# A change to a kernel

A Trainium2 kernel in raw Bass. Each change is traced through the code before it is run; then its result is given, and at the end why.

## The inputs

From the reference program:

~~~python
kernel_name = 'mk_xattn_ffn_d4_seqx_r8_6072d8'
~~~

The reference program's inputs, by name, type and shape:

~~~text
x: float32 [4, 512, 128]
ctx_1024: float32 [4, 32, 128]
mask_B_ik0: int32 [4]
mask_Bx1xSxS2_bk1: bool [4, 1, 512, 32]
L0_xattn_Wq: float32 [128, 512]
L0_xattn_Wk: float32 [128, 512]
L0_xattn_Wv: float32 [128, 512]
L0_xattn_Wo: float32 [512, 128]
L0_xattn_bo: float32 [128]
L0_ffn_gate_w: float32 [8, 128]
L0_ffn_gate_b: float32 [8]
L0_ffn_expert_bias: float32 [8]
L0_ffn_w1: float32 [8, 128, 512]
L0_ffn_b1: float32 [8, 512]
L0_ffn_w2: float32 [8, 512, 128]
L0_ffn_b2: float32 [8, 128]
L1_xattn_Wq: float32 [128, 128]
L1_xattn_Wk: float32 [128, 128]
L1_xattn_Wv: float32 [128, 128]
L1_xattn_Wo: float32 [128, 128]
L1_ffn_gate: float32 [128, 16]
L1_ffn_W1: float32 [16, 128, 256]
L1_ffn_b1: float32 [16, 256]
L1_ffn_W2: float32 [16, 256, 128]
L1_ffn_b2: float32 [16, 128]
L2_xattn_Wq: float32 [128, 128]
L2_xattn_bq: float32 [128]
L2_xattn_Wk: float32 [128, 128]
L2_xattn_bk: float32 [128]
L2_xattn_Wv: float32 [128, 128]
L2_xattn_bv: float32 [128]
L2_xattn_Wo: float32 [128, 128]
L2_xattn_bo: float32 [128]
L2_ffn_fast_b: float32 [16, 16]
L2_ffn_w_fc: float32 [512, 128]
L2_ffn_w_proj: float32 [128, 512]
L2_ffn_u: float32 [512, 16]
L2_ffn_v: float32 [16, 128]
L2_ffn_gate: float32 []
L3_xattn_Wq: float32 [128, 128]
L3_xattn_Wk: float32 [128, 128]
L3_xattn_Wv: float32 [128, 128]
L3_xattn_Wo: float32 [128, 128]
L3_ffn_signatures_raw: float32 [64, 128]
L3_ffn_knot_values: float32 [8]
L3_ffn_temperature: float32 [1]
L3_ffn_compress_w1: float32 [128, 32]
L3_ffn_compress_b1: float32 [32]
L3_ffn_compress_w2: float32 [32, 2]
L3_ffn_compress_b2: float32 [2]
L3_ffn_spline_w1: float32 [64, 2, 16]
L3_ffn_spline_b1: float32 [64, 16]
L3_ffn_spline_w2: float32 [64, 16, 1]
L3_ffn_spline_b2: float32 [64, 1]
L3_ffn_directions: float32 [64, 128]
L3_ffn_norm_gamma: float32 [128]
L3_ffn_norm_beta: float32 [128]
L3_ffn_output_scale: float32 [1]
~~~

## The kernel

This version passes the check below. Parts that the changes do not touch are left out, as marked.

~~~python
from contextlib import ExitStack
import concourse.bass as bass
from concourse import mybir
F32 = mybir.dt.float32
F32R = mybir.dt.float32r
U8 = mybir.dt.uint8
I32 = mybir.dt.int32
ALU = mybir.AluOpType
ACT = mybir.ActivationFunctionType
AX_X = mybir.AxisListType.X
P = 128
B, S, D = 4, 512, 128
W = S // P
# ... lines 14 to 23 left out
KNOTS = 8
CL, TPC = 8, 8
NT = CL * TPC
T = B * W
# ... lines 28 to 33 left out
GRID = 16
TAB = 4 * GRID + 1 + D
COMP = 32
def build(nc, A, out):
    ctx = ExitStack()
    with ctx:
        def sb(name, cols, parts=P, dt=F32):
            return ctx.enter_context(nc.sbuf_tensor(name, [parts, cols], dt))
        def sem(name):
            return ctx.enter_context(nc.semaphore(name))
# ... lines 44 to 46 left out
        bank = [ctx.enter_context(nc.psum_tensor(f"bank{i}", [P, 512], F32)) for i in range(8)]
# ... lines 48 to 54 left out
        mhalf = sb("mhalf", 2 * W)
# ... lines 56 to 85 left out
        aB = {2: VW0, 4: VW0, 6: sb("aB6", B * 512)}
# ... lines 87 to 98 left out
        xnT_all = sb("xnT_all", B * S)
# ... lines 100 to 120 left out
        count = sb("count", 16)
# ... lines 122 to 134 left out
        wall = sb("wall", 2 * 4096)
# ... lines 136 to 152 left out
        raw = sb("raw", NT)
        sgq = sb("sgq", 2 * NT)
        rhs7 = sb("rhs7", CL + NT)
        csum = sb("csum", 2 * CL)
        cw1 = sb("cw1", COMP)
        cb1 = sb("cb1", 1, parts=COMP)
        cw2 = sb("cw2", 2, parts=COMP)
        cb2 = sb("cb2", 2)
        table = sb("table", TAB, parts=NT)
        knots = sb("knots", KNOTS)
        dknots = sb("dknots", KNOTS)
# ... lines 164 to 172 stand in the diff
        one7 = wall[:, T * NT:2 * T * NT]
        oneT7 = eT[0:NT, 0:2 * S]
        h7 = e_sb[0:COMP, 0:2 * S]
        comp7 = sb("comp7", T * 2)
        par7 = kB[:, 0:T * (TAB - D)]
        g7, g7b = (kB[:, T * (TAB - D) + i * T * GRID:T * (TAB - D) + (i + 1) * T * GRID] for i in range(2))
        mag7 = sb("mag7", T)
        y7 = h_sb[:, 0:B * S]
        xb7 = h_sb[:, B * S:2 * B * S]
# ... lines 182 to 188 left out
        s_c7 = sem("s_c7")
# ... lines 190 to 194 left out
        s_var = sem("s_var")
        s_rstd = sem("s_rstd")
# ... lines 197 to 206 left out
        s_pw = sem("s_pw")
        s_bo = sem("s_bo")
        s_lg = sem("s_lg")
        s_cs = sem("s_cs")
# ... lines 211 to 218 left out
        s_on = sem("s_on")
# ... lines 220 to 222 left out
        s_res = sem("s_res")
# ... lines 224 to 252 left out
        s_gad = sem("s_gad")
        s_h5, s_r5, s_q5 = sem("s_h5"), sem("s_r5"), sem("s_q5")
        s_sc, s_hc7, s_hg7, s_cp7, s_cb7, s_th7 = (sem(n) for n in (
            "s_sc", "s_hc7", "s_hg7", "s_cp7", "s_cb7", "s_th7"))
        s_sg, s_ex, s_oh, s_ohP, s_ohT, s_tb, s_par, s_yd, s_o7 = (sem(n) for n in (
            "s_sg", "s_ex", "s_oh", "s_ohP", "s_ohT", "s_tb", "s_par", "s_yd", "s_o7"))
# ... lines 259 to 273 stand in the diff
        att_before = {2: 0, 4: 4, 6: 8}
        moe_before = {1: 0, 3: 4}
        tile_before = {1: 0, 3: SLOT_TILES[1]}
        gather_before = {1: 0, 3: 16 * T * TOPK[1]}
        landed = {1: 16 * W * TOPK[1], 3: 16 * W * (TOPK[1] + TOPK[3])}
        def norm_no(l, b):
            return 4 * l + b
# ... lines 281 to 283 left out
        rowbuf = nc.dram_tensor("rowbuf", (NR * P, D), F32, kind="Internal").ap()
        loads = {}
        block = ctx.enter_context(nc.Block())
        @block.sync
        def _(sp):
            def load(s, dst, src):
                sp.dma_start(dst, src).then_inc(s, 16)
                loads[s.name] = loads.get(s.name, 0) + 16
# ... lines 292 to 346 left out
            sp.wait_ge(s_set, 8)
# ... lines 348 to 357 left out
            def tile_load(at, u):
                sp.dma_start(tile_of(xs, u), rowbuf[bass.ds(at * P, P)]).then_inc(s_xs[u // GT], 16)
            def tile_store(at, u):
                sp.dma_start(rowbuf[bass.ds(at * P, P)], tile_of(ys, u)).then_inc(s_ys[u // GT], 16)
            for l in MOE:
                E, C = MOE[l]
                tb = tile_before[l]
                if l == 1:
                    load(s_wall, wall[:, 0:E * C * P].rearrange("p (e f) -> p e f", e=E), A[f"w1_{l}"].rearrange("e p f -> p e f"))
                    load(s_wall, wall[:, WHALF:WHALF + E * C * P].rearrange("p (e f) -> p e f", e=E), A[f"w2_{l}"].rearrange("e p f -> p e f"))
                    sp.wait_ge(s_pp, 8)
                else:
                    load(s_wall, wall[:, 0:E * C * P].rearrange("p (e f) -> p e f", e=E), A[f"w1_{l}"].rearrange("e p f -> p e f"))
                    load(s_wall, wall[:, WHALF:WHALF + E * C * P].rearrange("p (e f) -> p e f", e=E), A[f"w2_{l}"].rearrange("e p f -> p e f"))
# ... lines 372 to 375 left out
                sp.wait_ge(s_es, 1 if l == 1 else 2)
                now = tiles_of(0)
                sp.wait_ge(s_sc_x, gather_before[l] + 16 * T * TOPK[l])
                for u in range(BODY):
                    tile_load(now[u], u)
                for i in range(1, SLOT_TILES[l] // BODY):
                    after = tiles_of(i)
                    for u in range(BODY):
                        sp.wait_ge(s_xt, tb + (i - 1) * BODY + u + 1)
                        tile_load(after[u], u)
                        sp.wait_ge(s_yb, tb + (i - 1) * BODY + u + 1)
                        tile_store(now[u], u)
                    now = after
# ... lines 389 to 396 stand in the diff
        @block.gpsimd
        def _(pool):
            nc.gpsimd.memset(mhalf[:, :], -0.5).then_inc(s_set, 1)
            nc.gpsimd.memset(onerow[:, :], 1.0).then_inc(s_set, 1)
            nc.gpsimd.memset(ones[:, :], 1.0).then_inc(s_res, 1)
            nc.gpsimd.memset(vZ[:, :], 0.0).then_inc(s_set, 1)
# ... lines 403 to 408 left out
            pool.wait_ge(s_res, 1)
            def power(n):
                pool.wait_ge(s_var, n + 1)
# ... lines 412 to 414 left out
                nc.gpsimd.tensor_tensor(rstd[:, :], veps[:, :], mhalf[:, 0:W], ALU.pow).then_inc(s_pw, 1)
                pool.wait_ge(s_pw, n + 1)
                nc.gpsimd.tensor_tensor(nmr[:, :], nmr[:, :], rstd[:, :], ALU.mult).then_inc(s_rstd, 1)
            def scatter(l, b, part):
                pool.wait_ge(s_slot, (b + 1) if l == 1 else B + b + 1)
                if b == 0 and part == 0:
                    pool.wait_ge(s_zero[l], loads[s_zero[l].name])
# ... lines 422 to 434 left out
            def add_bo(b):
                pool.wait_ge(s_xn, norm_no(4, b) + 1)
                nc.gpsimd.tensor_tensor(tile_of(x, b, S).rearrange("p (w f) -> p w f", w=W),
                                        tile_of(x, b, S).rearrange("p (w f) -> p w f", w=W),
                                        bo4[:, :].unsqueeze(1).to_broadcast([P, W, D]), ALU.add).then_inc(s_bo, 1)
# ... lines 440 to 482 left out
            def subtract(t):
# ... lines 484 to 487 left out
                nc.gpsimd.tensor_tensor(tile_of(e_sb, t % 2, 512).rearrange("p (h j) -> p h j", h=H),
                                        tile_of(s_sb, t % 2, 512).rearrange("p (h j) -> p h j", h=H),
                                        mx[:, (t % 2) * H:(t % 2 + 1) * H].unsqueeze(2).to_broadcast([P, H, SK]), ALU.subtract).then_inc(s_sub, 1)
            for n in range(24, 27):
                power(n)
            for t in range(T):
                subtract(t)
# ... lines 495 to 497 left out
                    power(28 + (t - 9) // W)
            power(30)
            power(31)
            pool.wait_ge(s_c7, loads["s_c7"])
            for b in range(B):
                pool.wait_ge(s_res, 21)
# ... lines 504 to 516 stand in the diff
            def bn(n, src):
                for w in range(W):
                    v.bn_stats(stats[:, w * 6:w * 6 + 6], src(w))
                dve.drain()
                if n:
                    dve.wait_ge(s_rstd, n)
# ... lines 523 to 525 left out
                v.tensor_scalar_add(veps[:, :], mv[:, 1:2 * W:2], EPS).then_inc(s_var, 1)
            def stats_of(n, b):
                dve.drain()
                bn(n, lambda w: tile_of(x, b * W + w))
            def normed(n, b, dst=None):
                dve.wait_ge(s_rstd, n + 1)
                if n:
                    dve.wait_ge(s_xT, n)
                for w in range(W):
                    i = v.tensor_scalar(tile_of(xn if dst is None else dst, w), tile_of(x, b * W + w), mv[:, 2 * w:2 * w + 1],
                                        rstd[:, w:w + 1], ALU.subtract, ALU.mult)
                i.then_inc(s_xn, 1)
# ... lines 538 to 540 left out
            def add_y(layer, b):
                k = res_before[layer]
                dve.wait_ge(s_y, b + (k + 1))
                if layer == 4:
                    dve.wait_ge(s_bo, b + 1)
                y = o_ps[b % 2] if layer == 5 else y_ps
                v.tensor_tensor(tile_of(x, b, S), tile_of(x, b, S), y[:, :], ALU.add).then_inc(s_res, 1)
# ... lines 548 to 571 left out
            dve.wait_ge(s_c0, loads["s_c0"])
            v.tensor_tensor(hcT[:, :].rearrange("p (b j) -> p b j", b=B), ctxT[:, :].rearrange("p (b j) -> p b j", b=B),
                            peT[:, :].unsqueeze(1).to_broadcast([P, B, SK]), ALU.add)
            v.tensor_copy(ctxR[:, :].rearrange("p (b r j) -> p b r j", b=B, r=HC),
                          ctxT[:, :].rearrange("p (b j) -> p b j", b=B).unsqueeze(2).to_broadcast([P, B, HC, SK])).then_inc(s_hc, 1)
# ... lines 577 to 583 left out
            def prepare(l, stage):
                i_l = AL.index(l)
                if stage == 0:
                    if l == 2:
                        dve.wait_ge(s_ca, loads["s_ca"])
# ... lines 589 to 599 left out
                elif stage <= B:
                    b = stage - 1
                    v.tensor_tensor(kB[:, b * 512:(b + 1) * 512].rearrange("p (h j) -> p h j", h=H),
                                    kT[:, b * SK:(b + 1) * SK].unsqueeze(1).to_broadcast([P, H, SK]),
                                    mask16[:, :].unsqueeze(2).to_broadcast([P, H, SK]), ALU.mult).then_inc(s_kB, 1)
                else:
# ... lines 606 to 610 left out
                    v.tensor_copy(vb[:, :, HC * DH:VC], mask4[:, :].unsqueeze(1).to_broadcast([P, B * 4, HC])).then_inc(s_vB, 1)
# ... lines 612 to 621 left out
            def ternary(wt, s0, parts):
# ... lines 623 to 628 left out
                v.tensor_tensor(ab[:, :], ab[:, :], t5[:, :], ALU.subtract).then_inc(s_pv, 1)
            def prepare5(stage):
                if stage == 0:
                    dve.wait_ge(s_c5, loads["s_c5"])
# ... lines 633 to 646 left out
                else:
                    dve.wait_ge(s_pp, 12)
                    v.scalar_tensor_tensor(wfcT[:, :], bank[1][:, :], gate5[:, 0:1], wfcT[:, :], ALU.mult, ALU.add).then_inc(s_pv, 1)
            def prepare7(stage):
# ... lines 651 to 653 left out
                dve.wait_ge(s_c7, loads["s_c7"])
# ... lines 655 to 682 left out
            wide = [P, 32, KW]
# ... lines 684 to 698 left out
            def first_largest(one, vals, n, tiles=T):
                w_ = [P, tiles, n]
                most, largest = gred[:, 0:tiles], gred[:, tiles:2 * tiles]
                v.tensor_reduce(most, vals, AX_X, ALU.max)
                dve.drain()
                v.tensor_tensor(one, vals, most.unsqueeze(2).to_broadcast(w_), ALU.is_equal)
                dve.drain()
                v.tensor_tensor(one, one, desc[:, 16 - n:16].unsqueeze(1).to_broadcast(w_), ALU.mult)
                dve.drain()
                v.tensor_reduce(largest, one, AX_X, ALU.max)
                dve.drain()
                v.tensor_tensor(one, one, largest.unsqueeze(2).to_broadcast(w_), ALU.is_equal)
                dve.drain()
# ... lines 712 to 840 left out
            def max_sub(l, t):
# ... lines 842 to 848 left out
                if l == 6:
# ... lines 850 to 854 left out
                    v.tensor_reduce(m, kept, AX_X, ALU.max).then_inc(s_mx, 1)
# ... lines 856 to 860 left out
                v.tensor_tensor(tile_of(e_sb, t % 2, 512).rearrange("p (h j) -> p h j", h=H), s,
                                m.unsqueeze(2).to_broadcast([P, H, SK]), ALU.subtract).then_inc(s_sub, 1)
            def normalise(l, p):
                g = att_before[l] * W + 2 * p
                o = o_ps[p % 2][:, 0:8 * VC].rearrange("p (c v) -> p c v", c=8)
                r = rs[:, :].rearrange("p (c h) -> p c h", c=8)
                dve.wait_ge(s_o, g + 2)
                v.reciprocal(r, o[:, :, HC * DH:VC])
                dve.drain()
                if p % 2 == 0 and p:
                    dve.wait_ge(s_oP, att_before[l] + p // 2)
                v.tensor_tensor(tile_of(on, p % 2, 2 * P).rearrange("p (c h d) -> p c h d", c=8, h=HC),
                                o[:, :, 0:HC * DH].rearrange("p c (h d) -> p c h d", h=HC),
                                r.unsqueeze(3).to_broadcast([P, 8, HC, DH]), ALU.mult).then_inc(s_on, 1)
            def period(l, t):
                if 0 <= t + 1 < T:
                    max_sub(l, t + 1)
                if t >= 3 and t % 2 and t < T + 3:
                    normalise(l, (t - 3) // 2)
                if l == 2 and t in (3, 7):
                    b = (t + 5) // W
                    add_experts(1, b)
                    stats_of(norm_no(2, b), b)
                if l == 4 and t in LATE:
                    b = LATE.index(t) + 1
                    add_experts(3, b)
                    stats_of(norm_no(4, b), b)
                if l == 6 and t == 1:
                    stats_of(norm_no(6, 3), 3)
                if t >= 8 and t % W == 0 and t < 8 + T:
                    b = t // W - 2
                    add_y(l, b)
                    stats_of(norm_no(l + 1, b), b)
# ... lines 894 to 908 left out
            def moe(l):
                E, C = MOE[l]
                tb, n = tile_before[l], MOE[l][1] * P
                def add_bias(s, u, e):
                    dve.wait_ge(s_my, s + (tb + 1))
                    v.tensor_tensor(tile_of(ys, u), bank[6 + u % 2][:, 0:P], b2all[:, bass.ds(e * P, P)], ALU.add).then_inc(s_yb, 1)
                def weight(s, e):
                    if s >= RING:
                        dve.wait_ge(s_hh, s + (tb + 1 - RING))
                    v.tensor_copy(w1s[l][s % RING], wall[:, bass.ds(e * n, n)]).then_inc(s_wc, 1)
# ... lines 919 to 990 left out
            for t in range(-1, 18):
                period(4, t)
            squares(0)
            squares(1)
            period(4, 20)
            for b in range(2):
                add_y(5, b)
                stats_of(24 + b, b)
                squares(b + 2)
            add_y(5, 2)
            stats_of(26, 2)
            add_y(5, 3)
            def c7_(i):
                return c7[:, i * T * 8:(i + 1) * T * 8]
            def per_tile(i):
# ... lines 1006 to 1041 stand in the diff
                v.tensor_scalar(buf, buf, 1.0, None, ALU.add)
                dve.drain()
                v.reciprocal(buf, buf)
# ... lines 1045 to 1086 stand in the diff
                v.tensor_tensor(g, g, par[:, ws, 2 * GRID:3 * GRID], ALU.add)
                dve.drain()
                v.scalar_tensor_tensor(g, g, 0.0, par[:, ws, 3 * GRID:4 * GRID], ALU.max, ALU.mult)
                dve.drain()
                m = mag7[:, ws]
                v.tensor_reduce(m, g, AX_X, ALU.add)
                dve.drain()
                v.tensor_tensor(m, m, par[:, ws, 4 * GRID], ALU.add)
# ... lines 1095 to 1119 stand in the diff
            for b in range(B):
                act.dma_start(tile_of(x, b, S).rearrange("p (w f) -> p w f", w=W),
                              A["x"][b].rearrange("(w p) f -> p w f", p=P)).then_inc(s_x[b], 16)
            def copy_xT(n, dst):
                act.wait_ge(s_xT, n + 1)
                a.copy(dst, xT_ps[:, :]).then_inc(s_xnT, 1)
            def all_of(b):
                return tile_of(xnT_all, b, S)
            def w_exp(b):
                act.wait_ge(s_sub0, b + 1)
                p = tile_of(p0, b % 2, 256)
                a.activation(p, p, ACT.Exp, scale=DH0 ** -0.5).then_inc(s_exp0, 1)
            def w_copy(b):
                act.wait_ge(s_pP0, b + 1)
                a.copy(tile_of(pT0, b % 2, 512), e_ps[b % 2][0:64, :]).then_inc(s_pT0, 1)
# ... lines 1135 to 1150 left out
            def normed(l, b):
                n = norm_no(l, b)
                act.wait_ge(s_rstd, n + 1)
                act.wait_ge(s_xT, n)
                dst = {3: tile_of(xn_all, b, S), 7: tile_of(xn7, b, S)}.get(l, xn)
                for w in range(W):
                    i = a.activation(tile_of(dst, w), tile_of(x, b * W + w), ACT.Identity, bias=nmr[:, w:w + 1], scale=rstd[:, w:w + 1])
                i.then_inc(s_xn, 1)
            def turned(l, b):
                n = norm_no(l, b)
                act.wait_ge(s_xT, n + 1)
                if l == 4:
                    a.activation(all_of(b), xT_ps[:, :], ACT.Identity, bias=ones[:, 0:1]).then_inc(s_xnT, 1)
                else:
                    a.copy(all_of(b), xT_ps[:, :]).then_inc(s_xnT, 1)
            def exp(l, t):
                act.wait_ge(s_sub, att_before[l] * W + t + 1)
                e = tile_of(e_sb, t % 2, 512)
                a.activation(e, e, ACT.Exp, scale=1.0 if l == 2 else DH ** -0.5).then_inc(s_exp, 1)
            def copy(l, t):
                act.wait_ge(s_e, att_before[l] * W + t + 1)
                a.copy(tile_of(eT, t % 2, 512), e_ps[t % 2][:, :]).then_inc(s_eT, 1)
            def copy_o(l, b):
                act.wait_ge(s_oP, att_before[l] + b + 1)
                a.copy(oT[:, :], y_ps[:, :]).then_inc(s_oT, 1)
            def copy_logits(b):
                act.wait_ge(s_g, B + b + 1)
                a.copy(lg3[:, b * 64:(b + 1) * 64], xT_ps[:, 0:64]).then_inc(s_lg, 1)
            def period(l, t):
                if l == 2 and t in (1, 5, 9):
                    turned(2, (t + 3) // W)
                if l == 4 and t - 1 in LATE:
                    turned(4, LATE.index(t - 1) + 1)
                if l == 6 and t == 4:
                    turned(6, 3)
                if t >= 11 and t % W == 3 and t < 11 + T:
                    turned(l + 1, (t - 11) // W)
                if l == 2 and t >= 13 and t % W == 1:
                    copy_logits((t - 13) // W)
                if 0 <= t < T:
                    copy(l, t)
                if 0 <= t + 1 < T:
                    exp(l, t + 1)
                if t >= 6 and t % W == 2 and t < 6 + T:
                    copy_o(l, (t - 6) // W)
                if l == 2 and t in (0, 4, 8):
                    normed(2, (t + 4) // W)
                if l == 4 and t in LATE:
                    normed(4, LATE.index(t) + 1)
                if l == 6 and t == 2:
                    normed(6, 3)
                if t >= 9 and t % W == 1 and t < 9 + T:
                    normed(l + 1, (t - 9) // W)
            def prepare(l, stage):
                i_l = AL.index(l)
                if stage == 0:
                    if l == 2:
                        act.wait_ge(s_ca, loads["s_ca"])
# ... lines 1209 to 1211 left out
                    else:
                        a.copy(kT[:, :], bank[0][:, 0:P]).then_inc(s_kT, 1)
                else:
                    b = stage - 1
                    act.wait_ge(s_a, 4 * i_l + b + 1)
                    a.copy(aB[l][:, b * 512:(b + 1) * 512], bank[b % 2][:, :]).then_inc(s_aB, 1)
            def moe(l):
                E, C = MOE[l]
                tb = tile_before[l]
                def rows(s, u, early):
# ... lines 1222 to 1224 left out
                    a.copy(tile_of(xsT, u % 2), bank[4 + u % 2][:, 0:P]).then_inc(s_xc, 1)
# ... lines 1226 to 1252 left out
            def gate_exp():
                act.wait_ge(s_gsub, 1)
                a.activation(gk[:, :], gk[:, :], ACT.Exp).then_inc(s_gexp, 1)
            act.wait_ge(s_cm, loads["s_cm"])
# ... lines 1257 to 1271 left out
            for t in range(-1, 18):
                period(4, t)
            relu5(0)
            for t in (18, 19):
                period(4, t)
            relu5(1)
            period(4, 21)
            relu5(2)
            period(4, 23)
            normed(6, 0)
            turned(6, 0)
            relu5(3)
            normed(6, 1)
            turned(6, 1)
            normed(6, 2)
# ... lines 1287 to 1324 stand in the diff
        @block.tensor
        def _(pe):
            mm = nc.tensor.matmul
            def transposes(n, src=None):
                pe.wait_ge(s_xn, n + 1)
                if not (isinstance(n, int) and n == 0):
# ... lines 1331 to 1334 left out
            def bias_then(layer):
                if layer in bo_row:
                    mm(y_ps[:, :], onerow[0:1, :], bo_row[layer][0:1, :], start=True, stop=False, skip_group_check=True)
            def y_matmul(layer, w, lhsT, rhs, first=True, last=True):
                biased = layer in bo_row
                return mm(tile_of(y_ps, w), lhsT, rhs, start=(first and not biased), stop=last, skip_group_check=biased)
# ... lines 1341 to 1350 left out
            def w_out(b):
                pe.wait_ge(s_res, b + 1)
# ... lines 1353 to 1399 left out
            def out0(g):
                if g == 0:
                    pe.wait_ge(s_pv, 2)
                    pe.wait_ge(s_c1, loads["s_c1"])
# ... lines 1404 to 1408 left out
            pe.wait_ge(s_c0, loads["s_c0"])
# ... lines 1410 to 1435 left out
            pe.wait_ge(s_cm, loads["s_cm"])
# ... lines 1437 to 1447 left out
            ranks(1, 3)
            slot_list(1)
            def turn_x(l, b):
                n = norm_no(l, b)
                src = {3: tile_of(xn_all, b, S), 7: tile_of(xn7, b, S)}.get(l, xn)
                pe.wait_ge(s_xn, n + 1)
# ... lines 1454 to 1459 stand in the diff
            def scores(l, t):
                g = att_before[l] * W + t
                if t % W == 0:
                    pe.wait_ge(s_xnT, norm_no(l, t // W) + 1)
                if t >= 2 and l == 6:
                    pe.wait_ge(s_cs, t - 1)
                elif t >= 2:
                    pe.wait_ge(s_sub, g - 1)
                mm(s_ps[t % 2][:, :], tile_of(xnT_all, t), aB[l][:, (t // W) * 512:(t // W + 1) * 512], start=True, stop=True).then_inc(s_s, 1)
            def e_turn(l, t):
                pe.wait_ge(s_exp, att_before[l] * W + t + 1)
                for c in range(4):
                    i = nc.tensor.transpose(tile_of(e_ps[t % 2], c), e_sb[:, (t % 2) * 512 + c * P:(t % 2) * 512 + (c + 1) * P], ident[:, :])
                i.then_inc(s_e, 1)
            def outputs(l, t):
                p, at = t // 2, (t % 2) * 4 * VC
                pe.wait_ge(s_eT, att_before[l] * W + t + 1)
                if p >= 2:
                    pe.wait_ge(s_on, att_before[l] * 2 + p - 1)
                elif l == 6:
                    pe.wait_ge(s_res, res_before[6] + p)
                for c in range(4):
                    i = mm(o_ps[p % 2][:, at + c * VC:at + (c + 1) * VC],
                           eT[:, (t % 2) * 512 + c * P:(t % 2) * 512 + (c + 1) * P],
                           vB[l][:, ((t // W) * 4 + c) * VC:((t // W) * 4 + c + 1) * VC], start=True, stop=True)
                i.then_inc(s_o, 1)
            def o_turn(l, b):
                pe.wait_ge(s_on, att_before[l] * 2 + 2 * b + 2)
                pe.wait_ge(s_res, b + (res_before[l] + 1))
                for w in range(W):
                    i = nc.tensor.transpose(tile_of(y_ps, w), tile_of(on, w), ident[:, :])
                i.then_inc(s_oP, 1)
            def project(l, b):
                pe.wait_ge(s_oT, att_before[l] + b + 1)
                for w in range(W):
                    i = mm(tile_of(y_ps, w), tile_of(oT, w), wo[l][:, :], start=True, stop=True)
                i.then_inc(s_y, 1)
            def period(l, t):
                if 0 <= t + 2 < T:
                    scores(l, t + 2)
                if t >= 6 and t % W == 2 and t < 6 + T:
                    o_turn(l, (t - 6) // W)
                if 0 <= t < T:
                    e_turn(l, t)
                if t >= 7 and t % W == 3 and t < 7 + T:
                    project(l, (t - 7) // W)
                if 0 <= t - 1 < T:
                    outputs(l, t - 1)
                if l == 2 and t in (0, 4, 8):
                    turn_x(2, (t + 4) // W)
                if l == 4 and t in LATE:
                    turn_x(4, LATE.index(t) + 1)
                if l == 6 and t == 3:
                    turn_x(6, 3)
                if t >= 10 and t % W == 2 and t < 10 + T:
                    turn_x(l + 1, (t - 10) // W)
                if l == 2 and t >= 12 and t % W == 0:
                    logits(3, (t - 12) // W)
            def prepare(l, stage):
                i_l = AL.index(l)
                if stage == 0:
                    if l == 2:
                        pe.wait_ge(s_ca, loads["s_ca"])
                    if l != 2:
                        pe.wait_ge(s_aB, 4 * i_l)
                    mm(bank[0][:, 0:P], wk[l][:, :], ctxT[:, :], start=True, stop=True).then_inc(s_k, 1)
# ... lines 1526 to 1530 left out
                else:
# ... lines 1532 to 1537 left out
                    mm(bank[b % 2][:, :], wq[l][:, :], kB[:, b * 512:(b + 1) * 512], start=True, stop=True).then_inc(s_a, 1)
            def prepare5(stage):
                if stage < 2:
                    if stage == 0:
                        pe.wait_ge(s_c5, loads["s_c5"])
# ... lines 1543 to 1547 left out
                    if stage == 1:
                        mm(bank[0][0:16, 0:P], fbT[:, :], v5[:, :], start=True, stop=True).then_inc(s_pp, 1)
                else:
                    pe.wait_ge(s_pv, 12)
                    mm(bank[1][:, :], t1[:, :], u5T[:, :], start=True, stop=True).then_inc(s_pp, 1)
# ... lines 1553 to 1626 left out
            def hidden5(b):
                pe.wait_ge(s_xnT, norm_no(5, b) + 1)
                for c in range(4):
                    if b:
                        pe.wait_ge(s_r5, b * 4 + (c - 3))
                    mm(bank[2 + c][:, :], tile_of(wfcT, c), tile_of(xnT_all, b, S), start=True, stop=True).then_inc(s_h5, 1)
            def second5(b):
                pe.wait_ge(s_q5, b * 4 + 4)
                if b < 2:
                    pe.wait_ge(s_on, 4 * B - 1 + b)
                else:
                    pe.wait_ge(s_res, b + res_before[5])
# ... lines 1639 to 1644 left out
            for t in range(-2, 17):
                period(4, t)
            hidden5(0)
            period(4, 18)
            hidden5(1)
            period(4, 19)
            second5(0)
            hidden5(2)
            period(4, 22)
            second5(1)
            turn_x(6, 0)
            hidden5(3)
            second5(2)
            turn_x(6, 1)
            second5(3)
            for t in range(-2, 0):
                period(6, t)
            turn_x(6, 2)
            def scores7(b):
# ... lines 1664 to 1710 stand in the diff
    pos = np.arange(SK, dtype=f)[:, None]
    denom = np.power(f(10000.0), f(2.0) * np.arange(D // 2, dtype=f) / f(D))
    ang = pos / denom
    pe = np.zeros((SK, D), f)
    pe[:, 0::2] = np.sin(ang)
    pe[:, 1::2] = np.cos(ang)
# ... lines 1717 to 1736 left out
    I = {k: np.asarray(v) for k, v in inputs.items()}
# ... lines 1738 to 1781 left out
~~~

## The check

Each version is built for the chip and then run in the instruction-level simulator with its race detector on. The run must end, and the outputs must be finite and agree with the reference within bounds. A version can fail by a data race, a semaphore race, a deadlock, NaN or inf, wrong values, a read of memory that it has not written, or a refusal by the build. The simulator fills memory that was never written with NaN and refuses most reads of bytes that still belong to an earlier tile.

## Change 1, to the kernel above

~~~diff
--- before.py
+++ after.py
@@ -164,9 +164,9 @@
         temp = sb("temp", 2)
         oscale = sb("oscale", 1)
         gamma, beta = sb("gamma", P), sb("beta", P)
-        sc7 = aB[4][:, 0:T * NT]
+        sc7 = aB[4][:, 0:T * (CL + NT)]
         c7 = sb("c7", 8 * T * 8)
-        part7 = xnT_all[:, 0:2 * (KNOTS - 1) * T * 8]
+        part7 = wall[:, 2 * T * NT:2 * T * NT + (KNOTS - 1) * T * 8]
         idx7 = sb("idx7", T * 8, dt=I32)
         st7, mv7, ve7, rs7, nm7 = sb("st7", T * 6), sb("mv7", T * 2), sb("ve7", T), sb("rs7", T), sb("nm7", T)
         sel7 = wall[:, 0:T * NT]
@@ -259,15 +259,19 @@
         s_xb = sem("s_xb")
         s_ev = sem("s_ev")
         s_n7 = sem("s_n7")
+        s_gm7 = sem("s_gm7")
+        s_p7 = sem("s_p7")
         s_out = sem("s_out")
         def tile_of(buf, i, n=P):
             return buf[:, i * n:(i + 1) * n]
+        def score_bank(b):
+            return bank[(0, 0, 4, 5)[b]]
+        def hidden_bank(b):
+            return bank[(2, 3, 1, 6)[b]]
         def one_bank(b):
-            return bank[(0, 1, 6, 7)[b]]
+            return bank[(1, 6, 0, 1)[b]]
         def table_bank(w):
-            return bank[(2, 3, 4, 5, 0, 1, 6, 7)[w // 2]]
-        def hidden_bank(b):
-            return bank[(1, 6, 7, 0)[b]]
+            return bank[(2, 3, 4, 5, 6, 7, 0, 1)[w // 2]]
         def rank_bank(l, b):
             return bank[6] if l == 1 else bank[2 + b]
         res_before = {0: 0, 2: 4, 4: 8, 5: 12, 6: 16}
@@ -389,8 +393,11 @@
                 for u in range(BODY):
                     sp.wait_ge(s_yb, tb + SLOT_TILES[l] - BODY + u + 1)
                     tile_store(now[u], u)
-            for b in range(B):
-                sp.wait_ge(s_o7, b + 1)
+            for b in (0, 2, 1, 3):
+                if b < 2:
+                    sp.wait_ge(s_p7, b + 1)
+                else:
+                    sp.wait_ge(s_o7, b - 1)
                 sp.dma_start(out[b].rearrange("(w p) f -> p w f", p=P),
                              tile_of(y7, b, S).rearrange("p (w f) -> p w f", w=W)).then_inc(s_out, 16)
             sp.wait_ge(s_out, 16 * B)
@@ -504,13 +511,22 @@
                 nc.gpsimd.tensor_tensor(tile_of(xb7, b, S).rearrange("p (w f) -> p w f", w=W),
                                         tile_of(x, b, S).rearrange("p (w f) -> p w f", w=W),
                                         beta[:, :].unsqueeze(1).to_broadcast([P, W, D]), ALU.add).then_inc(s_xb, 1)
-            for hf in range(2):
-                h = slice(hf * T // 2, (hf + 1) * T // 2)
-                pool.wait_ge(s_var, 33 + hf)
-                nc.gpsimd.tensor_scalar(nm7[:, h], mv7[:, hf * T:(hf + 1) * T:2], -1.0, None, ALU.mult)
-                nc.gpsimd.tensor_tensor(rs7[:, h], ve7[:, h], mhalf[:, :], ALU.pow).then_inc(s_pw, 1)
-                pool.wait_ge(s_pw, 33 + hf)
-                nc.gpsimd.tensor_tensor(nm7[:, h], nm7[:, h], rs7[:, h], ALU.mult).then_inc(s_rstd, 1)
+            def batch7(buf, b):
+                return tile_of(buf, b, S).rearrange("p (w f) -> p w f", w=W)
+            pool.wait_ge(s_var, 33)
+            nc.gpsimd.tensor_scalar(nm7[:, 0:T // 2], mv7[:, 0:T:2], -1.0, None, ALU.mult)
+            nc.gpsimd.tensor_tensor(rs7[:, 0:T // 2], ve7[:, 0:T // 2], mhalf[:, :], ALU.pow).then_inc(s_pw, 1)
+            pool.wait_ge(s_pw, 33)
+            nc.gpsimd.tensor_tensor(nm7[:, 0:T // 2], nm7[:, 0:T // 2], rs7[:, 0:T // 2], ALU.mult).then_inc(s_rstd, 1)
+            for b in range(2):
+                pool.wait_ge(s_n7, b + 1)
+                nc.gpsimd.tensor_tensor(batch7(y7, b), batch7(y7, b), gamma[:, :].unsqueeze(1).to_broadcast([P, W, D]), ALU.mult).then_inc(s_gm7, 1)
+            pool.wait_ge(s_gm7, 1)
+            nc.gpsimd.tensor_tensor(batch7(y7, 0), batch7(y7, 0), batch7(xb7, 0), ALU.add).then_inc(s_p7, 1)
+            pool.wait_ge(s_var, 34)
+            nc.gpsimd.tensor_tensor(rs7[:, T // 2:T], ve7[:, T // 2:T], mhalf[:, :], ALU.pow).then_inc(s_rstd, 1)
+            pool.wait_ge(s_gm7, 2)
+            nc.gpsimd.tensor_tensor(batch7(y7, 1), batch7(y7, 1), batch7(xb7, 1), ALU.add).then_inc(s_p7, 1)
         @block.vector
         def _(dve):
             v = nc.vector
@@ -1006,36 +1022,45 @@
                 return c7_(i).rearrange("p (w n) -> p w n", w=T)
             n_sc = CL + NT
             def cluster_scores(b):
-                dve.wait_ge(s_sc, b + 1)
-                v.tensor_scalar(per_tile(0)[:, b * W:(b + 1) * W], bank[2 + b][:, 0:W * n_sc].rearrange("p (w n) -> p w n", w=W)[:, :, 0:CL],
+                dve.wait_ge(s_ev, b + 1)
+                v.tensor_scalar(per_tile(0)[:, b * W:(b + 1) * W], tile_of(sc7, b, W * n_sc).rearrange("p (w n) -> p w n", w=W)[:, :, 0:CL],
                                 temp[:, 1:2], 88.0, ALU.mult, ALU.min).then_inc(s_sg, 1)
-            for t in range(-1, 20):
+            for t in range(-1, 16):
                 period(6, t)
-            cluster_scores(0)
+                if t == 14:
+                    cluster_scores(0)
+            add_y(6, 2)
+            dve.drain()
+            normalise(6, 7)
+            stats_of(norm_no(7, 2), 2)
             cluster_scores(1)
-            period(6, 20)
-            cluster_scores(2)
-            def calibrate(dst, fl):
-                idx, low, dif, t = c7_(4), c7_(5), c7_(6), c7_(7)
-                n = T * 8
-                v.tensor_copy(idx7[:, :], fl)
-                dve.drain()
-                v.scalar_tensor_tensor(low, idx7[:, :], float(KNOTS - 2), fl, ALU.min, ALU.is_gt)
-                dve.drain()
-                v.scalar_tensor_tensor(idx, idx7[:, :], float(KNOTS - 2), low, ALU.min, ALU.subtract)
+            add_y(6, 3)
+            stats_of(norm_no(7, 3), 3)
+            TH = T // 2
+            def part_of(buf, hf, n=8):
+                return buf[:, hf * TH * n:(hf + 1) * TH * n]
+            def by_tile(i, hf):
+                return part_of(c7_(i), hf).rearrange("p (w n) -> p w n", w=TH)
+            def calibrate(dst, fl, hf):
+                idx, low, t = (part_of(c7_(i), hf) for i in (4, 5, 7))
+                whole = part_of(idx7, hf)
+                n = TH * 8
+                v.tensor_copy(whole, fl)
+                dve.drain()
+                v.scalar_tensor_tensor(low, whole, float(KNOTS - 2), fl, ALU.min, ALU.is_gt)
+                dve.drain()
+                v.scalar_tensor_tensor(idx, whole, float(KNOTS - 2), low, ALU.min, ALU.subtract)
                 dve.drain()
                 v.tensor_tensor(t, fl, idx, ALU.subtract)
+                dve.drain()
+                line = part7[:, (KNOTS - 1) * n:2 * (KNOTS - 1) * n]
                 for k in range(KNOTS - 1):
-                    v.tensor_scalar(part7[:, k * n:(k + 1) * n], idx, float(k), knots[:, k:k + 1], ALU.is_equal, ALU.mult)
+                    v.tensor_scalar(tile_of(line, k, n), t, dknots[:, k:k + 1], knots[:, k:k + 1], ALU.mult, ALU.add)
+                dve.drain()
                 for k in range(KNOTS - 1):
-                    v.tensor_scalar(part7[:, (KNOTS - 1 + k) * n:(KNOTS + k) * n], idx, float(k), dknots[:, k:k + 1], ALU.is_equal, ALU.mult)
-                dve.drain()
-                v.tensor_reduce(low, part7[:, 0:(KNOTS - 1) * n].rearrange("p (k n) -> p n k", k=KNOTS - 1), AX_X, ALU.add)
-                v.tensor_reduce(dif, part7[:, (KNOTS - 1) * n:2 * (KNOTS - 1) * n].rearrange("p (k n) -> p n k", k=KNOTS - 1), AX_X, ALU.add)
-                dve.drain()
-                v.tensor_tensor(t, t, dif, ALU.mult)
-                dve.drain()
-                v.tensor_tensor(dst, t, low, ALU.add)
+                    v.scalar_tensor_tensor(tile_of(part7, k, n), idx, float(k), tile_of(line, k, n), ALU.is_equal, ALU.mult)
+                dve.drain()
+                v.tensor_reduce(dst, part7[:, 0:(KNOTS - 1) * n].rearrange("p (k n) -> p n k", k=KNOTS - 1), AX_X, ALU.add)
                 dve.drain()
             def sigmoid(buf, count):
                 dve.wait_ge(s_ex, count)
@@ -1045,42 +1070,34 @@
                 dve.drain()
                 v.tensor_scalar(buf, buf, float(KNOTS - 1), None, ALU.mult)
                 dve.drain()
-            cluster_scores(3)
-            sigmoid(c7_(0), 1)
-            dve.wait_ge(s_hc7, B)
-            calibrate(c7_(1), c7_(0))
-            dve.wait_ge(s_cp7, B)
-            v.tensor_tensor(comp7[:, :].rearrange("p (w i) -> p w i", w=T), bank[2][:, 0:2 * T].rearrange("p (w i) -> p w i", w=T),
-                            cb2[:, :].unsqueeze(1).to_broadcast([P, T, 2]), ALU.add).then_inc(s_cb7, 1)
-            first_largest(per_tile(2), per_tile(1), CL)
-            dve.wait_ge(s_ev, B)
-            v.tensor_tensor(sel7[:, :].rearrange("p (w c t) -> p w c t", w=T, t=TPC),
-                            sc7[:, :].rearrange("p (w c t) -> p w c t", w=T, t=TPC),
-                            per_tile(2).unsqueeze(3).to_broadcast([P, T, CL, TPC]), ALU.mult)
-            dve.drain()
-            v.tensor_reduce(per_tile(0), sel7[:, :].rearrange("p (w c t) -> p w t c", w=T, t=TPC), AX_X, ALU.add)
-            dve.drain()
-            v.tensor_scalar(c7_(0), c7_(0), temp[:, 1:2], 88.0, ALU.mult, ALU.min).then_inc(s_sg, 1)
-            sigmoid(c7_(0), 2)
-            calibrate(c7_(1), c7_(0))
-            first_largest(per_tile(3), per_tile(1), TPC)
-            for b in range(B):
-                ws = slice(b * W, (b + 1) * W)
-                v.tensor_tensor(one7[:, b * W * NT:(b + 1) * W * NT].rearrange("p (w c t) -> p w c t", w=W, t=TPC),
-                                per_tile(2)[:, ws].unsqueeze(3).to_broadcast([P, W, CL, TPC]),
-                                per_tile(3)[:, ws].unsqueeze(2).to_broadcast([P, W, CL, TPC]), ALU.mult).then_inc(s_oh, 1)
-            dve.wait_ge(s_th7, 1)
+            def cluster_of(hf):
+                calibrate(part_of(c7_(1), hf), part_of(c7_(0), hf), hf)
+                first_largest(by_tile(2, hf), by_tile(1, hf), CL, TH)
+            def tile_pick(hf):
+                v.tensor_tensor(part_of(sel7, hf, NT).rearrange("p (w c t) -> p w c t", w=TH, t=TPC),
+                                part_of(sc7, hf, n_sc).rearrange("p (w n) -> p w n", w=TH)[:, :, CL:].rearrange("p w (c t) -> p w c t", t=TPC),
+                                by_tile(2, hf).unsqueeze(3).to_broadcast([P, TH, CL, TPC]), ALU.mult)
+                dve.drain()
+                v.tensor_reduce(by_tile(0, hf), part_of(sel7, hf, NT).rearrange("p (w c t) -> p w t c", w=TH, t=TPC), AX_X, ALU.add)
+                dve.drain()
+                v.tensor_scalar(part_of(c7_(0), hf), part_of(c7_(0), hf), temp[:, 1:2], 88.0, ALU.mult, ALU.min).then_inc(s_sg, 1)
+            def tile_of_cluster(hf):
+                calibrate(part_of(c7_(1), hf), part_of(c7_(0), hf), hf)
+                first_largest(by_tile(3, hf), by_tile(1, hf), TPC, TH)
+                for b in (2 * hf, 2 * hf + 1):
+                    ws = slice((b % 2) * W, (b % 2 + 1) * W)
+                    v.tensor_tensor(one7[:, b * W * NT:(b + 1) * W * NT].rearrange("p (w c t) -> p w c t", w=W, t=TPC),
+                                    by_tile(2, hf)[:, ws].unsqueeze(3).to_broadcast([P, W, CL, TPC]),
+                                    by_tile(3, hf)[:, ws].unsqueeze(2).to_broadcast([P, W, CL, TPC]), ALU.mult).then_inc(s_oh, 1)
             par = par7[:, :].rearrange("p (w n) -> p w n", w=T)
             co = comp7[:, :].rearrange("p (w i) -> p w i", w=T)
-            def half(buf, hf, n):
-                return buf[:, hf * (T // 2) * n:(hf + 1) * (T // 2) * n].rearrange("p (w n) -> p w n", n=n)
-            for hf in range(2):
-                ws = slice(hf * T // 2, (hf + 1) * T // 2)
-                wide = [P, T // 2, GRID]
-                g, g2 = half(g7, hf, GRID), half(g7b, hf, GRID)
+            def splines(hf):
+                ws = slice(hf * TH, (hf + 1) * TH)
+                over = [P, TH, GRID]
+                g, g2 = (part_of(buf, hf, GRID).rearrange("p (w n) -> p w n", n=GRID) for buf in (g7, g7b))
                 dve.wait_ge(s_par, 4 * hf + 4)
-                v.tensor_tensor(g, par[:, ws, 0:GRID], co[:, ws, 0:1].to_broadcast(wide), ALU.mult)
-                v.tensor_tensor(g2, par[:, ws, GRID:2 * GRID], co[:, ws, 1:2].to_broadcast(wide), ALU.mult)
+                v.tensor_tensor(g, par[:, ws, 0:GRID], co[:, ws, 0:1].to_broadcast(over), ALU.mult)
+                v.tensor_tensor(g2, par[:, ws, GRID:2 * GRID], co[:, ws, 1:2].to_broadcast(over), ALU.mult)
                 dve.drain()
                 v.tensor_tensor(g, g, g2, ALU.add)
                 dve.drain()
@@ -1095,25 +1112,44 @@
                 dve.drain()
                 v.tensor_scalar(m, m, oscale[:, 0:1], None, ALU.mult)
                 dve.drain()
-                for w in range(hf * T // 2, (hf + 1) * T // 2):
+                for w in range(hf * TH, (hf + 1) * TH):
                     v.scalar_tensor_tensor(tile_of(y7, w), table_bank(w)[:, (w % 2) * TAB + TAB - D:(w % 2 + 1) * TAB],
                                            mag7[:, w:w + 1], tile_of(xn7, w), ALU.mult, ALU.add)
                 dve.drain()
-                for w in range(hf * T // 2, (hf + 1) * T // 2):
+                for w in range(hf * TH, (hf + 1) * TH):
                     v.bn_stats(st7[:, w * 6:w * 6 + 6], tile_of(y7, w))
                 dve.drain()
-                for w in range(hf * T // 2, (hf + 1) * T // 2):
+                for w in range(hf * TH, (hf + 1) * TH):
                     v.bn_aggr(mv7[:, 2 * w:2 * w + 2], st7[:, w * 6:w * 6 + 6])
                 dve.drain()
                 v.tensor_scalar_add(ve7[:, ws], mv7[:, hf * T + 1:(hf + 1) * T:2], EPS).then_inc(s_var, 1)
-            for b in range(B):
-                y = tile_of(y7, b, S)
-                dve.wait_ge(s_n7, b + 1)
-                y3 = y.rearrange("p (w f) -> p w f", w=W)
-                v.tensor_tensor(y3, y3, gamma[:, :].unsqueeze(1).to_broadcast([P, W, D]), ALU.mult)
-                dve.drain()
-                dve.wait_ge(s_xb, b + 1)
-                v.tensor_tensor(y, y, tile_of(xb7, b, S), ALU.add).then_inc(s_o7, 1)
+            sigmoid(part_of(c7_(0), 0), 1)
+            cluster_of(0)
+            cluster_scores(2)
+            tile_pick(0)
+            cluster_scores(3)
+            sigmoid(part_of(c7_(0), 0), 2)
+            tile_of_cluster(0)
+            dve.wait_ge(s_cp7, B)
+            v.tensor_tensor(comp7[:, :].rearrange("p (w i) -> p w i", w=T), bank[7][:, 0:2 * T].rearrange("p (w i) -> p w i", w=T),
+                            cb2[:, :].unsqueeze(1).to_broadcast([P, T, 2]), ALU.add).then_inc(s_cb7, 1)
+            sigmoid(part_of(c7_(0), 1), 3)
+            cluster_of(1)
+            tile_pick(1)
+            sigmoid(part_of(c7_(0), 1), 4)
+            tile_of_cluster(1)
+            dve.wait_ge(s_th7, 1)
+            splines(0)
+            splines(1)
+            for w in range(TH, T):
+                v.scalar_tensor_tensor(tile_of(y7, w), tile_of(y7, w), mv7[:, 2 * w:2 * w + 1], gamma[:, :], ALU.subtract, ALU.mult)
+            dve.drain()
+            dve.wait_ge(s_rstd, 34)
+            dve.wait_ge(s_xb, B)
+            for w in range(TH, T):
+                i = v.scalar_tensor_tensor(tile_of(y7, w), tile_of(y7, w), rs7[:, w:w + 1], tile_of(xb7, w), ALU.mult, ALU.add)
+                if w % W == W - 1:
+                    i.then_inc(s_o7, 1)
         @block.scalar
         def _(act):
             a = nc.scalar
@@ -1287,38 +1323,51 @@
             period(6, -1)
             turned(6, 2)
             def tile_scores(b):
-                act.wait_ge(s_sg, b + 1)
-                a.copy(sc7[:, b * W * NT:(b + 1) * W * NT].rearrange("p (w n) -> p w n", w=W),
-                       bank[2 + b][:, 0:W * (CL + NT)].rearrange("p (w n) -> p w n", w=W)[:, :, CL:]).then_inc(s_ev, 1)
-            for t in range(20):
-                period(6, t)
-            tile_scores(0)
-            tile_scores(1)
-            period(6, 21)
-            tile_scores(2)
-            period(6, 23)
-            act.wait_ge(s_c7, loads["s_c7"])
-            act.wait_ge(s_sg, B)
-            a.activation(c7[:, 0:T * 8], c7[:, 0:T * 8], ACT.Exp).then_inc(s_ex, 1)
-            tile_scores(3)
-            for b in range(B):
+                act.wait_ge(s_sc, b + 1)
+                a.copy(tile_of(sc7, b, W * (CL + NT)), score_bank(b)[:, 0:W * (CL + NT)]).then_inc(s_ev, 1)
+            def exp7(hf, count):
+                act.wait_ge(s_sg, count)
+                a.activation(c7[:, hf * T * 4:(hf + 1) * T * 4], c7[:, hf * T * 4:(hf + 1) * T * 4], ACT.Exp).then_inc(s_ex, 1)
+            def gelu7(b):
                 act.wait_ge(s_hc7, b + 1)
                 if b >= 2:
                     act.wait_ge(s_cp7, b - 1)
                 a.activation(tile_of(h7, b % 2, S), hidden_bank(b)[0:COMP, :], ACT.Gelu, bias=cb1[:, 0:1]).then_inc(s_hg7, 1)
-            act.wait_ge(s_cb7, 1)
-            a.activation(comp7[:, :], comp7[:, :], ACT.Tanh).then_inc(s_th7, 1)
-            act.wait_ge(s_sg, B + 1)
-            a.activation(c7[:, 0:T * 8], c7[:, 0:T * 8], ACT.Exp).then_inc(s_ex, 1)
-            for b in range(B):
-                act.wait_ge(s_ohP, b + 1)
-                a.copy(tile_of(oneT7, b % 2, S), one_bank(b)[0:NT, :]).then_inc(s_ohT, 1)
-                for w in range(2 * b, 2 * b + 2):
+            def table_rows(hf):
+                for b in (2 * hf, 2 * hf + 1):
+                    act.wait_ge(s_ohP, b + 1)
+                    a.copy(tile_of(oneT7, b % 2, S), one_bank(b)[0:NT, :]).then_inc(s_ohT, 1)
+                for w in range(4 * hf, 4 * hf + 4):
                     act.wait_ge(s_tb, w + 1)
                     a.copy(par7[:, 2 * w * (TAB - D):(2 * w + 2) * (TAB - D)].rearrange("p (w n) -> p w n", w=2),
                            table_bank(2 * w)[:, 0:2 * TAB].rearrange("p (w n) -> p w n", w=2)[:, :, 0:TAB - D]).then_inc(s_par, 1)
+            for t in range(15):
+                period(6, t)
+                if t == 13:
+                    tile_scores(0)
+            copy(6, 15)
+            turned(7, 1)
+            tile_scores(1)
+            act.wait_ge(s_c7, loads["s_c7"])
+            exp7(0, 2)
+            copy_o(6, 3)
+            normed(7, 2)
+            turned(7, 2)
+            tile_scores(2)
+            normed(7, 3)
+            turned(7, 3)
+            tile_scores(3)
+            exp7(0, 4)
+            exp7(1, 5)
             for b in range(B):
-                act.wait_ge(s_rstd, 33 + b // 2)
+                gelu7(b)
+            act.wait_ge(s_cb7, 1)
+            a.activation(comp7[:, :], comp7[:, :], ACT.Tanh).then_inc(s_th7, 1)
+            table_rows(0)
+            exp7(1, B + 2)
+            table_rows(1)
+            act.wait_ge(s_rstd, 33)
+            for b in range(2):
                 for w in range(b * W, (b + 1) * W):
                     i = a.activation(tile_of(y7, w), tile_of(y7, w), ACT.Identity, bias=nm7[:, w:w + 1], scale=rs7[:, w:w + 1])
                 i.then_inc(s_n7, 1)
@@ -1454,6 +1503,8 @@
                 pe.wait_ge(s_xnT, n)
                 if l == 3 and b:
                     pe.wait_ge(s_lg, b)
+                if l == 7 and b in (1, 2):
+                    pe.wait_ge(s_ev, b)
                 for w in range(W):
                     i = nc.tensor.transpose(tile_of(xT_ps, w), tile_of(src, w), ident[:, :])
                 i.then_inc(s_xT, 1)
@@ -1664,47 +1715,62 @@
                 n = CL + NT
                 pe.wait_ge(s_xnT, norm_no(7, b) + 1)
                 for w in range(W):
-                    i = mm(bank[2 + b][:, w * n:(w + 1) * n], tile_of(xnT_all, b * W + w), rhs7[:, :], start=True, stop=True)
+                    i = mm(score_bank(b)[:, w * n:(w + 1) * n], tile_of(xnT_all, b * W + w), rhs7[:, :], start=True, stop=True)
                 i.then_inc(s_sc, 1)
             def compress7(b):
                 mm(hidden_bank(b)[0:COMP, :], cw1[:, :], tile_of(xnT_all, b, S), start=True, stop=True).then_inc(s_hc7, 1)
-            for t in range(18):
-                period(6, t)
-            pe.wait_ge(s_c7, loads["s_c7"])
-            scores7(0)
-            scores7(1)
-            for t in (18, 19):
-                period(6, t)
-            scores7(2)
-            pe.wait_ge(s_on, 6 * B)
-            compress7(0)
-            compress7(1)
-            period(6, 22)
-            scores7(3)
-            pe.wait_ge(s_res, 21)
-            compress7(2)
-            compress7(3)
-            pe.wait_ge(s_ev, 1)
-            for b in range(B):
+            def compressed7(b):
                 pe.wait_ge(s_hg7, b + 1)
                 for w in range(W):
                     t = b * W + w
-                    i = mm(bank[2][:, 2 * t:2 * t + 2], h7[:, (b % 2) * S + w * P:(b % 2) * S + (w + 1) * P], cw2[:, :], start=True, stop=True)
+                    i = mm(bank[7][:, 2 * t:2 * t + 2], h7[:, (b % 2) * S + w * P:(b % 2) * S + (w + 1) * P], cw2[:, :], start=True, stop=True)
                 i.then_inc(s_cp7, 1)
-            pe.wait_ge(s_cb7, 1)
-            for b in range(B):
+            def turn_ones(b):
                 pe.wait_ge(s_oh, b + 1)
                 for w in range(W):
                     t = b * W + w
                     i = nc.tensor.transpose(one_bank(b)[0:NT, w * P:(w + 1) * P], one7[:, t * NT:(t + 1) * NT], ident[:, :])
                 i.then_inc(s_ohP, 1)
-            for b in range(B):
+            def table_of(b):
                 pe.wait_ge(s_ohT, b + 1)
                 for w in range(W):
                     t = b * W + w
                     i = mm(table_bank(t)[:, (t % 2) * TAB:(t % 2 + 1) * TAB], oneT7[:, (b % 2) * S + w * P:(b % 2) * S + (w + 1) * P], table[:, :], start=True, stop=True)
                     if w % 2:
                         i.then_inc(s_tb, 1)
+            for t in range(15):
+                period(6, t)
+                if t == 12:
+                    pe.wait_ge(s_c7, loads["s_c7"])
+                    scores7(0)
+            e_turn(6, 15)
+            outputs(6, 14)
+            project(6, 2)
+            outputs(6, 15)
+            scores7(1)
+            o_turn(6, 3)
+            project(6, 3)
+            pe.wait_ge(s_cs, T)
+            compress7(0)
+            compress7(1)
+            turn_x(7, 2)
+            scores7(2)
+            turn_x(7, 3)
+            scores7(3)
+            compress7(2)
+            compress7(3)
+            pe.wait_ge(s_res, 21)
+            for b in range(B):
+                compressed7(b)
+            for hf in range(2):
+                if hf:
+                    pe.wait_ge(s_cb7, 1)
+                turn_ones(2 * hf)
+                turn_ones(2 * hf + 1)
+                if hf == 0:
+                    pe.wait_ge(s_ev, B)
+                table_of(2 * hf)
+                table_of(2 * hf + 1)
 def constants(np):
     f = np.float32
     rows = np.arange(P)
~~~

### Trace

1. Hunks in order.
- `sc7` widens from 1024 to 16·72 = 1152 columns of `aB[4]`. `part7` moves from `xnT_all` to `wall[:, 2048:2944]`.
- `s_gm7` and `s_p7` are new. `score_bank` is (0,0,4,5), `hidden_bank` (2,3,1,6), `one_bank` (1,6,0,1), `table_bank` (2,3,4,5,6,7,0,1).
- SP stores batches in the order 0,2,1,3, on `s_p7` and `s_o7`.
- Pool takes the gamma and beta work of batches 0 and 1. The second half's `rs7` is a lone `pow`.
- DVE works in halves, `calibrate` is rewritten, and the layer 6 tail is unrolled.
- ACT evacuates whole score rows and exponentiates halves, also with an unrolled tail.
- PE `turn_x` gains `s_ev` waits for b = 1, 2. Its tail is reordered, and the compressed result goes to `bank[7]`.

2. Do the shapes fit? `aB[l][:, b*512:(b+1)*512]` shows `aB[4]` has 2048 columns, so 1152 fits. In `calibrate`, n = 64: the products take `part7` 0:448 and `line` takes 448:896, which is its exact width. `sel7` ends at 1024 and `one7` at 2048, so `part7` does not meet them. `part_of(sc7, hf, n_sc)` is 576 columns, two batches of 288. Scores use 288 of a bank's 512 fp32 columns; tables use 386.

3. Is the new `calibrate` the same function? Before: t·dif + low, each selected by idx == k. Now `line_k = t*dknots_k + knots_k`, masked by `is_equal, ALU.mult`, and summed over k. It is the same value up to rounding. Both pointer scalars are fp32. A drain stands between t and `line`, between `line` and the products, and before the reduce.

4. Does dropping later periods lose work? DVE formerly did `add_y(6,2)` at t=16, `normalise(6,7)` at 17 and `add_y(6,3)` at 20; all three are written out. ACT: t=15 `turned(7,1)` and copy 15, 17 `normed(7,2)`, 18 `copy_o(6,3)`, 19 `turned(7,2)`, 21 and 23 for batch 3: all present. PE: e_turn 15, outputs 14 and 15, project 2 and 3, o_turn 3, turn_x 2 and 3: all present.

5. Scores written into bank 0 during layer 6: is that bank in use? The aliases of `xT_ps`, `y_ps`, `o_ps`, `s_ps`, `e_ps` are left out. The old waits fit `xT_ps` = 0, `y_ps` = 7, `o_ps` = {1,6}, and the others in 2–5. `scores7(0)` after t=12 waits `s_xnT` ≥ 29, so `turned(7,0)` has read `xT_ps`. `turn_x(7,1)` at t=14 waits `s_ev` ≥ 1, so ACT has evacuated it. `scores7(1)` waits `s_xnT` ≥ 30, and `turn_x(7,2)` waits `s_ev` ≥ 2. Bank 0 alternates properly under that map.

6. Can that alternation deadlock? `turn_x(7,1)` needs `tile_scores(0)`, after ACT period 13. That period needs e_turn 13 (PE t=13), subtract 14 (scores 14 from PE t=12), and `normed(7,1)`, whose statistics come from DVE t=12 after project 1 at PE t=11. All of these precede PE t=14's turn. DVE's `cluster_scores(0)` at the end of t=14 waits only for that same evacuation.

7. The tail: DVE `add_y(6,2)` needs project 2, issued before outputs 15. `normalise(6,7)` needs outputs 15, whose `s_on` value is 16+7-1 = 22, met at DVE t=13. `cluster_scores(1)` needs `s_ev` 2, from `turned(7,1)` then `scores7(1)`; neither needs `add_y(6,3)`. Then `exp7(0,2)`, `copy_o(6,3)`, project 3, `add_y(6,3)`. `o_turn(6,3)` needs `s_res` 20, which is 1+16+3, so `add_y(6,2)` satisfies it. No cycle.

8. Other banks. `compress7(0)` and `(1)` take 2 and 3 after `s_cs` ≥ 16 and after `outputs(6,15)` has waited for the last e copies. `scores7(2)` and `(3)` in 4 and 5 follow the same waits. `compress7(2)` and `(3)` in 1 and 6 follow `o_turn(6,3)`, which waits `s_on` ≥ 24, so `o_ps` has been read. `bank[7]` is written after `s_res` ≥ 21.

9. Ones and tables. Banks 1 and 6 are reused after `s_hg7` ≥ 4 in `compressed7(3)`. Tables of half 0 in 2–5 follow `s_hg7` and `s_ev` ≥ 4. In half 1, `s_cb7` frees bank 7. `table_of(1)` waited `s_ohT` 2, so bank 6 is read. `turn_ones(3)` reuses bank 1 after `s_ohT` 1. `table_of(3)` writes 0 and 1 after `s_ohT` 4, covering both earlier ones. `oneT7` tile 0 is rewritten only after ACT has passed `s_tb` 4.

10. Semaphore values. `s_sg` is DVE only: scores 0, 1, 2 give 3, `tile_pick(0)` 4, scores 3 give 5, `tile_pick(1)` 6. ACT waits 2, 4, 5, 6, and `s_ex` 1–4 matches the four sigmoids. Could `cluster_scores(2)` upset `exp7(0,4)`? It writes the other half of `c7_(0)`. `s_oh` 1, 2 are posted before DVE waits `s_cp7` 4; PE posts `s_cp7` before waiting `s_oh`, so neither order blocks.

11. Was `s_hc7` protection removed wrongly? `dve.wait_ge(s_hc7, B)` kept `part7` off `xnT_all` while compress read it. `part7` is no longer there. The `wall` columns last belonged to the layer 3 MoE weights, consumed long before, as far as the printed lines show. `h7` over `e_sb` follows `s_hc7`, behind e_turn 15 on PE.

12. Pool ending. `s_var` 33 and 34 come from the two splines; `s_pw` had 32, so 33 is its own. `mhalf` has 8 columns, matching. Does Pool read `xb7` unsynchronised? The `s_pw` 33 wait is for a Pool instruction after all `xb7` adds, and each core also stays in its own partitions, as the Trainium skill's GPSIMD page describes. The y7 adds wait `s_gm7` 1 and 2.

13. DVE's last batches compute (y − mean)·gamma, drain, then ·rs7 + xb7 after `s_rstd` 34 and `s_xb` 4. This equals the old formula. `s_o7` rises at w = 11 and 15, and SP waits 1 and 2 for batches 2 and 3, `s_p7` 1 and 2 for 0 and 1. `xn7` is covered by `s_par`, which ACT posts after all its `normed` calls.

14. Weighing: no fault was found. The riskiest access is `scores7(0)` and `(1)` sharing bank 0 with the live transpose bank, closed by `if l == 7 and b in (1, 2): pe.wait_ge(s_ev, b)`. The residual doubt is the hidden bank map and the hidden aliases of `VW0` and `wall`. The forecast is a pass.

Verdict before the run: it passes the check (chance of passing: 80 in 100).

### Result

The version passed the check. It also gave the right result on a Trainium2 chip.

## Why change 1 passed

A near version failed with a data race:

~~~text
PsumBankConflict: PSUM bank conflict (core 0): DVE READ(bank0) and the earlier Activation READ(bank0) both use PSUM bank 0, partitions 0-31, and nothing orders them: the earlier instruction is Activation instruction #587 and engine DVE is only synchronized with Activation instructions through #586.
Prior Instruction I-8084 : ACT TensorCopy wait:S[s_sc]>=2 out=[dt.float32@VW0_set+256:[[2048, 128], [1, 256]]] in=[dt.float32@bank0_set+8:[[512, 128], [72, 4], [1, 64]]]  update:S[s_ev]++1
[cut]
~~~

From that version to this one:

~~~diff
--- before.py
+++ after.py
@@ -165,7 +165,7 @@
         oscale = sb("oscale", 1)
         gamma, beta = sb("gamma", P), sb("beta", P)
-        sc7 = aB[4][:, 0:T * NT]
+        sc7 = aB[4][:, 0:T * (CL + NT)]
         c7 = sb("c7", 8 * T * 8)
-        part7 = xnT_all[:, 0:2 * (KNOTS - 1) * T * 8]
+        part7 = wall[:, 2 * T * NT:2 * T * NT + (KNOTS - 1) * T * 8]
         idx7 = sb("idx7", T * 8, dt=I32)
         st7, mv7, ve7, rs7, nm7 = sb("st7", T * 6), sb("mv7", T * 2), sb("ve7", T), sb("rs7", T), sb("nm7", T)
@@ -1023,10 +1023,10 @@
             n_sc = CL + NT
             def cluster_scores(b):
-                dve.wait_ge(s_sc, b + 1)
-                v.tensor_scalar(per_tile(0)[:, b * W:(b + 1) * W], score_bank(b)[:, 0:W * n_sc].rearrange("p (w n) -> p w n", w=W)[:, :, 0:CL],
+                dve.wait_ge(s_ev, b + 1)
+                v.tensor_scalar(per_tile(0)[:, b * W:(b + 1) * W], tile_of(sc7, b, W * n_sc).rearrange("p (w n) -> p w n", w=W)[:, :, 0:CL],
                                 temp[:, 1:2], 88.0, ALU.mult, ALU.min).then_inc(s_sg, 1)
             for t in range(-1, 16):
                 period(6, t)
-                if t == 12:
+                if t == 14:
                     cluster_scores(0)
             add_y(6, 2)
@@ -1075,7 +1075,6 @@
                 first_largest(by_tile(2, hf), by_tile(1, hf), CL, TH)
             def tile_pick(hf):
-                dve.wait_ge(s_ev, 2 * hf + 2)
                 v.tensor_tensor(part_of(sel7, hf, NT).rearrange("p (w c t) -> p w c t", w=TH, t=TPC),
-                                part_of(sc7, hf, NT).rearrange("p (w c t) -> p w c t", w=TH, t=TPC),
+                                part_of(sc7, hf, n_sc).rearrange("p (w n) -> p w n", w=TH)[:, :, CL:].rearrange("p w (c t) -> p w c t", t=TPC),
                                 by_tile(2, hf).unsqueeze(3).to_broadcast([P, TH, CL, TPC]), ALU.mult)
                 dve.drain()
@@ -1326,6 +1325,5 @@
             def tile_scores(b):
                 act.wait_ge(s_sc, b + 1)
-                a.copy(sc7[:, b * W * NT:(b + 1) * W * NT].rearrange("p (w n) -> p w n", w=W),
-                       score_bank(b)[:, 0:W * (CL + NT)].rearrange("p (w n) -> p w n", w=W)[:, :, CL:]).then_inc(s_ev, 1)
+                a.copy(tile_of(sc7, b, W * (CL + NT)), score_bank(b)[:, 0:W * (CL + NT)]).then_inc(s_ev, 1)
             def exp7(hf, count):
                 act.wait_ge(s_sg, count)
@@ -1507,5 +1505,4 @@
                     pe.wait_ge(s_lg, b)
                 if l == 7 and b in (1, 2):
-                    pe.wait_ge(s_sg, b)
                     pe.wait_ge(s_ev, b)
                 for w in range(W):
@@ -1772,5 +1769,4 @@
                 turn_ones(2 * hf + 1)
                 if hf == 0:
-                    pe.wait_ge(s_sg, B)
                     pe.wait_ge(s_ev, B)
                 table_of(2 * hf)
~~~

The easiest place to break was bank 0, where `score_bank` puts score batches 0 and 1. In the near version both engines read it: DVE's `cluster_scores` waited only for `s_sc`, and ACT's `tile_scores` waited for `s_sc` as well. The message names ACT's read I-8084, `wait:S[s_sc]>=2` with output `VW0_set+256`, so batch 1. The DVE partner is not named; it is likely `cluster_scores(1)`. PE's waits for both `s_sg` and `s_ev` ordered PE behind the two readers, not the readers against each other.

Here only ACT reads the score bank: `a.copy(tile_of(sc7, b, W * (CL + NT)), ...)`. DVE takes its cluster columns from `sc7` in SBUF after `dve.wait_ge(s_ev, b + 1)`. `sc7` therefore holds all 72 columns of each of 16 tiles, 1152 within the 2048 of `VW0`. PE then needs only `s_ev` before it reuses the bank.

In the kernel before the change both engines also read the score bank, there `bank[2 + b]`, but ACT's `act.wait_ge(s_sg, b + 1)` put it after DVE.

The deciding rule is in the PSUM page of the Trainium skill and in the message: two engines on one bank and quadrant must be ordered, two reads included.

The trace in hindsight. The forecast was right. Steps 5 and 6 decided it: `turn_x` waits for the evacuation of bank 0, and `cluster_scores(0)` waits for the same `s_ev`. The trace did not state that moving DVE's read to `sc7` leaves ACT the score bank's only reader, the very point on which the near version failed; it is implied by steps 1 and 6. Steps 5 and 8 rested on a guessed bank map, and step 11 on left-out uses of `wall`. The pass shows no conflict there in the simulated run, and the chip gave the right result; the map itself stays unprinted.

To carry over. When a change lets two engines start on one PSUM bank from the same semaphore, check that something orders the engines against each other, even if both only read; having one engine evacuate the bank and the other read the SBUF copy after its increment does so.
